# A change to a kernel

A Trainium2 kernel in raw Bass. Each change is traced through the code before it is run; then its result is given, and at the end why.

## The inputs

From the reference program:

~~~python
kernel_name = 'mk_adaln_ffn_d2_seqx_r8_36c87a'
~~~

The reference program's inputs, by name, type and shape:

~~~text
x: float32 [128, 32, 256]
itok_B_0_7: int32 [128]
L0_cond_weights: float32 [8, 32, 32]
L0_ffn_Wg: float32 [256, 4]
L0_ffn_bg: float32 [4]
L0_ffn_W1: float32 [4, 256, 1024]
L0_ffn_W2: float32 [4, 1024, 256]
L1_cond_Wg: float32 [256, 1024]
L1_cond_Wu: float32 [256, 1024]
L1_cond_Wd: float32 [1024, 256]
L1_cond_Ag: float32 [8, 256, 16]
L1_cond_Bg: float32 [8, 16, 1024]
L1_cond_Au: float32 [8, 256, 16]
L1_cond_Bu: float32 [8, 16, 1024]
L1_cond_Ad: float32 [8, 1024, 16]
L1_cond_Bd: float32 [8, 16, 256]
L1_ffn_weight: float32 [256, 256]
L1_ffn_scale_weight: float32 [256]
L1_ffn_bias: float32 [256]
~~~

## The kernel

This version passes the check below. Parts that the changes do not touch are left out, as marked.

~~~python
import concourse.bass as bass
from concourse import mybir
from contextlib import ExitStack
import numpy as np
P = 128
# ... lines 6 to 11 stand in the diff
BT = 512
GB = BT // P
NB0, NB1 = E * CAP // BT, TOK // BT
NAD = 8
C = 2
SB = BT // 32
# ... lines 18 to 20 left out
SEARCH_STEPS, SEARCH_BITS = 10, 3
HIGH_STEPS, LOW_BITS = 5, 15
CAND = 2 ** SEARCH_BITS - 1
SUMS = 4
RANK = 16
PAIR = 2
ROWB = 2 * HID
ROWP = D + E
# ... lines 29 to 31 left out
F2_COLS = {"cols": 9, "iota": P, "before": P, "restart": 2 * E * G, "behind": E * G, "gate_b": E,
           "scale": D, "out_bias": KD, "steps": HIGH_STEPS * CAND}
I_COLS = {"subj": G, "sample": TOK // 32}
def shape_constants():
# ... lines 36 to 38 left out
    return {
# ... lines 40 to 47 left out
        "steps": np.broadcast_to(np.concatenate([np.arange(1, CAND + 1) * 2.0 ** (SEARCH_BITS * (HIGH_STEPS - 1 - i))
                                                 for i in range(HIGH_STEPS)]).astype(np.float32), (P, CAND * HIGH_STEPS)),
        "behind": np.broadcast_to(np.repeat(np.arange(E - 1, -1, -1, dtype=np.float32), G), (P, E * G)),
    }
def adaln_moe_lora(nc, A, outT):
    f32, f32r, bf16 = mybir.dt.float32, mybir.dt.float32r, mybir.dt.bfloat16
    i32, u32, i16 = mybir.dt.int32, mybir.dt.uint32, mybir.dt.int16
    ALU, ACT, AX = mybir.AluOpType, mybir.ActivationFunctionType, mybir.AxisListType
# ... lines 56 to 60 left out
    with ctx:
        offset_of = {}
        cursor = [(nc.sbuf_base + 63) // 64 * 64]
        def sb(name, shape, dt):
            t = nc.alloc_sbuf_tensor_at(name, shape, dt, offset=cursor[0])
            offset_of[name] = cursor[0]
            cursor[0] += (int(np.prod(shape[1:])) * (2 if dt == bf16 else 4) + 31) // 32 * 32
            assert cursor[0] <= nc.sbuf_usable_end, (name, cursor[0])
            return t
        def two(name, shape):
            return sb(name + "_hi", shape, f32r), sb(name + "_lo", shape, f32r)
        def sem(name):
            return ctx.enter_context(nc.semaphore(name))
# ... lines 74 to 82 left out
        ident, iota, before, restart = vf["ident"], vf2["iota"], vf2["before"], vf2["restart"]
        cols, out_bias, gate_b, wf_scale = vf2["cols"], vf2["out_bias"], vf2["gate_b"], vf2["scale"]
# ... lines 85 to 87 left out
        steps = vf2["steps"].rearrange("p (i j) -> p i j", j=CAND)
# ... lines 89 to 129 left out
        w1, w2 = two("w1", [P, KD, HID]), two("w2", [P, KH, D])
        w1_raw, w2_raw = sb("w1_raw", [P, KD, HID], f32), sb("w2_raw", [P, KH, D], f32)
# ... lines 132 to 146 left out
        y_sb = [sb(f"y_sb{i}", [P, GB, D], f32) for i in range(2)]
        top_at = cursor[0]
        raw_wd, raw_bd = sb("raw_wd", [P, KH, D], f32), sb("raw_bd", [P, 1, D], f32)
# ... lines 150 to 152 left out
        bd_pair = [sb(f"bd_pair{i}", [P, 2, D], f32r) for i in range(2)]
# ... lines 154 to 156 left out
        wdT = sb("wdT", [P, KD, HID], f32)
# ... lines 158 to 170 left out
        goes_is, sample_id = sb("goes_is", [P, P], bf16), sb("sample_id", [P, P], bf16)
        pair_prod = sb("pair_prod", [P, NB1 * 2, NAD], f32)
        assert cursor[0] <= late_at
        cursor[0] = hid_at
        bdT = sb("bdT", [P, KD, P], f32)
# ... lines 176 to 194 stand in the diff
        before_b, ones_b = sb("before_b", [P, P], bf16), sb("ones_b", [P, P], bf16)
        score = sb("score", [P, E, G], f32)
        t_eg = [sb(f"t_eg{i}", [P, E, G], f32) for i in range(2)]
        above = sb("above", [P, E, 2, G], bf16)
# ... lines 199 to 201 left out
        thr_high, thr_bits = sb("thr_high", [P, E], i32), sb("thr_bits", [P, E], i32)
# ... lines 203 to 206 left out
        x1_first, x1T_first = sb("x1_first", [P, GB, D], f32), sb("x1T_first", [P, KD, BT], f32)
        first_id, slot_f = sb("first_id", [P, SB, 32], f32), sb("slot_f", [P, GB], f32)
        assert cursor[0] <= offset_of["xs1_hi"]
        cursor[0] = offset_of["w1_raw"]
        pick = sb("pick", [P, GB, BT], f32r)
        y_last = two("y_last", [P, GB, D])
        assert cursor[0] <= offset_of["pos_r"]
        cursor[0] = work_at
        x1_sb = [sb(f"x1_sb{i}", [P, GB, D], f32) for i in range(2)]
# ... lines 216 to 223 left out
        prod = [[sb(f"prod{j}_{i}", [P, BT], f32) for i in range(2)] for j in range(2)]
# ... lines 225 to 228 left out
        bank = [ctx.enter_context(nc.psum_tensor(f"bank{i}", [P, BT], f32)) for i in range(8)]
        def y_at(b, q):
            if b == NB0 - 1:
                return bank[4 + q][:, 0:D]
            return bank[2 + 2 * (b % 2) + q // 2][:, (q % 2) * D:(q % 2 + 1) * D]
# ... lines 234 to 238 left out
        fold_w_in, raw0_in, raw1_in, wg_in = sem("fold_w_in"), sem("raw0_in"), sem("raw1_in"), sem("wg_in")
        flat_out = sem("flat_out")
        x1_init, spare_out = sem("x1_init"), sem("spare_out")
        zeroed = sem("zeroed")
# ... lines 243 to 255 stand in the diff
        gathered, scattered = [sem(f"gathered{i}") for i in range(GB)], sem("scattered")
        up0, gelu0, hid0, down0 = sem("up0"), sem("gelu0"), sem("hid0"), sem("down0")
        xsT, xs_hi, xs_lo = sem("xsT"), sem("xs_hi"), sem("xs_lo")
        y_out = sem("y_out")
# ... lines 260 to 276 left out
        def pieces(t):
            n = max(1, 1024 // t.shape[2])
            return [slice(a, min(a + n, t.shape[1])) for a in range(0, t.shape[1], n)]
# ... lines 280 to 283 left out
        SPLITS1 = [*(p for r, w in ((wg_raw, wg), (wu_raw, wu)) for k in range(KD) for p in halves(r, *w, k)),
                   *rows_of(a_raw[:, 0:KD, :], *ag, KD), *rows_of(a_raw[:, KD:2 * KD, :], *au, KD),
                   *halves(b_raw[:, :, 0:HID], *bg, 0), *halves(b_raw[:, :, HID:2 * HID], *bu, 0),
                   *rows_of(raw_wd, *wd, 2), *rows_of(raw_bd, *bd, 1)]
# ... lines 288 to 301 stand in the diff
            n = BT // 2 if b in (0, NB0 - 1) else BT
            return b, s % KH, part, slice(part * n, (part + 1) * n), slice(0, n)
# ... lines 304 to 311 stand in the diff
        def last_stores(queue, side):
            t, n = NB1 - 1, SB // 4
            mine = [[(2 * j + side) * n + i for i in range(n)] for j in range(2)]
            to = [[queue.value_load(sample_at[0:1, t * SB + i:t * SB + i + 1], min_val=0, max_val=TOK // 32 - 1) for i in half]
                  for half in mine]
            for j in range(2):
                queue.wait_ge(out_ev, KD * (NB1 + j))
                for i, s_ in zip(mine[j], to[j]):
                    queue.dma_start(out_v[:, :, bass.ds(s_, 1), :], out_sb[1][:, :, i * 32:(i + 1) * 32].unsqueeze(2)
# ... lines 321 to 323 left out
        def _(sp):
# ... lines 325 to 332 left out
            for i in range(8):
                sp.dma_start(x_sb[:, i * GB:(i + 1) * GB, 0:D], x_v[:, i * GB:(i + 1) * GB, :]).then_inc(x_in[i], 16)
            sp.wait_ge(x_in[5], 16)
            def load_w1(e):
                sp.dma_start(w1_raw[:, :, :], A["L0_ffn_W1"][e].rearrange("(k p) n -> p k n", p=P)).then_inc(raw0_in, 16)
# ... lines 338 to 341 left out
            for dst, src in ((wfT, A["wfT"]), (wdT, A["wdT"]), (bdT, A["bdT"])):
                sp.dma_start(dst[:, :, :], src.rearrange("(k p) n -> p k n", p=P)).then_inc(fold_w_in, 16)
            sp.wait_ge(zeroed, 2)
            for rows, n in ((x1_rows, D), (flat_rows, ROWP)):
# ... lines 346 to 365 left out
            for e in range(1, E):
                if e == 1:
                    sp.wait_ge(lo0, LO_ALL)
# ... lines 369 to 379 left out
            for i, part in enumerate(b_all):
                sp.dma_start(b_rows[i * P:(i + 1) * P, :], part[:, 0, 0:ROWB].bitcast(f32)).then_inc(b_out, 16)
                sp.dma_start(bd_rows[i * P:(i + 1) * P, :], part[:, 0, ROWB:].bitcast(f32)).then_inc(b_out, 16)
            for t in range(NB1 - 1):
                sp.wait_ge(out_ev, KD * (t + 1))
                for i in range(SB):
                    s_ = sp.value_load(sample_at[0:1, t * SB + i:t * SB + i + 1], min_val=0, max_val=TOK // 32 - 1)
                    sp.dma_start(out_v[:, :, bass.ds(s_, 1), :], out_sb[t % 2][:, :, i * 32:(i + 1) * 32].unsqueeze(2)
# ... lines 388 to 392 left out
        def _(pool):
# ... lines 394 to 398 left out
            pool.tensor_copy(mix[96:128, :, 96:128], mix_row[96:128, :, :]).then_inc(mixed, 1)
# ... lines 400 to 410 left out
            def scatter(b):
                e, half = b // 2, b % 2
                if b:
                    pool.wait_ge(scattered, 16 * GB * b)
                for q in range(GB):
                    pool.wait_ge(y_out, GB * b + q + 1)
                    pool.indirect_dma_start(
# ... lines 418 to 423 stand in the diff
            for b in range(NB0):
                if b + 1 < NB0:
                    gather(b + 1)
                if b == 1:
# ... lines 428 to 474 left out
        def _(act):
# ... lines 476 to 482 left out
            for q in range(4):
                act.wait_ge(z_mm, q + 1)
                act.activation(zT[:, q, :], bank[q][:, 0:2 * P], ACT.Copy).then_inc(z_ev, 1)
            act.wait_ge(mix_rows, 1)
            act.wait_ge(zeroed, 3)
            for j in range(3):
                r = slice(32 * j, 32 * j + 32)
                act.activation(mix[r, :, r], mix_row[r, :, :], ACT.Copy).then_inc(mixed, 1)
# ... lines 491 to 493 left out
            for n in range(ITEMS - 1):
# ... lines 495 to 508 left out
                if n in (ROWS_FIRST + 3, ROWS_FIRST + 5):
# ... lines 510 to 512 left out
                    act.activation(w1[0][:, k, :], w1_raw[:, k, :], ACT.Copy).then_inc(hi0, 1)
                if n == G - 1:
                    act.wait_ge(raw0_in, 32)
                    for a in pieces(w2_raw):
                        act.activation(w2[0][:, a, :], w2_raw[:, a, :], ACT.Copy).then_inc(hi0, 1)
# ... lines 518 to 527 left out
            def slot_scales(b):
                act.activation(slot_p[:, b // 2, b % 2 * GB:(b % 2 + 1) * GB], xg[:, :, D + b // 2], ACT.Copy).then_inc(slot_in, 1)
# ... lines 530 to 547 left out
            def adapter_column(t, par, i):
                at_ = act.value_load(pair_at[0:1, bass.ds(2 * t + i, 1)], min_val=0, max_val=P - RANK)
# ... lines 550 to 557 left out
            act.activation(raw_bd[:, 0, :], bank[(ITEMS - 1) % 4][:, 0:D], ACT.Copy).then_inc(item_ev, 1)
            first_hi(1)
            for s in range(STEPS0):
                b, h, part, _, n = step0(s)
# ... lines 562 to 593 left out
                if b % 2 and b < NB0 - 1:
# ... lines 595 to 597 left out
                    act.activation(w1[0][:, :, hc], w1_raw[:, :, hc], ACT.Copy).then_inc(nw_hi, 1)
# ... lines 599 to 604 left out
            def adapter_columns(t, par, done):
                act.wait_ge(*done)
# ... lines 607 to 657 left out
        def _(dve):
            n_chain = 0
            def link(ins):
                nonlocal n_chain
                n_chain += 1
                ins.then_inc(chain, 1)
                dve.wait_ge(chain, n_chain)
            def over(ap, n):
                return ap.unsqueeze(len(ap.shape)).to_broadcast(list(ap.shape) + [n])
# ... lines 667 to 672 left out
            def z_masked(q):
                dve.wait_ge(z_tr, q + 1)
                src = bank[4 + q % 2][:, 0:2 * P].rearrange("p (g r) -> p g r", r=32)[:, :, 0:E]
                dve.tensor_tensor(z_own[:, :, q * G:(q + 1) * G].rearrange("p a (g e) -> p a g e", e=E),
                                  src.unsqueeze(1).to_broadcast([P, NAD, 8, E]),
                                  over(subj_mask[:, :, q * 8:(q + 1) * 8], E), ALU.mult).then_inc(z_in, 1)
# ... lines 679 to 687 left out
            dve.memset(ones_b[:, :], 1.0).then_inc(mix_rows, 1)
# ... lines 689 to 696 left out
            dve.wait_ge(logit_mm, 4)
            link(dve.tensor_tensor(logit[:, :, :].rearrange("p e g -> p g e"), bank[6][:, 0:P].rearrange("p (g e) -> p g e", e=E),
                                   gate_b.unsqueeze(1).to_broadcast([P, G, E]), ALU.add))
            def done(ins):
                nonlocal n_chain
                n_chain += 1
                ins.then_inc(chain, 1)
                return n_chain
# ... lines 705 to 710 left out
            dve.wait_ge(chain, i)
# ... lines 712 to 718 left out
            dve.wait_ge(chain, ge)
            ranked_ = rank_add(1)
            dve.wait_ge(chain, i)
            i = done(dve.tensor_tensor(m2[:, :], neg[:, :], rest_[:, :], ALU.max))
            dve.wait_ge(chain, ranked_)
            ranked_ = rank_subtract(1)
            dve.wait_ge(chain, i)
            i = done(dve.tensor_tensor(neg[:, :], m2[:, :], m1[:, :], ALU.subtract))
            dve.wait_ge(chain, ranked_)
            ranked_ = rank_add(2)
            dve.wait_ge(chain, i)
            i = done(dve.tensor_scalar(neg[:, :], neg[:, :], -87.0, None, ALU.max))
            dve.wait_ge(chain, ranked_)
            ranked_ = rank_subtract(2)
            dve.wait_ge(chain, i)
            i = done(dve.tensor_scalar(n_f[:, :], neg[:, :], LOG2E, MAGIC + 127.0, ALU.mult, ALU.add))
            dve.wait_ge(chain, ranked_)
            ranked_ = rank_add(3)
            dve.wait_ge(chain, i)
            i = done(dve.tensor_scalar(p1[:, :], n_f[:, :], -(MAGIC + 127.0), None, ALU.add))
            dve.tensor_scalar(n_i[:, :].bitcast(u32), n_f[:, :].bitcast(u32), 23, None, ALU.logical_shift_left)
            dve.wait_ge(chain, ranked_)
            ranked_ = rank_subtract(3)
            dve.wait_ge(chain, i)
            i = done(dve.scalar_tensor_tensor(r_[:, :], p1[:, :], -LN2_HI, neg[:, :], ALU.mult, ALU.add))
            dve.wait_ge(chain, ranked_)
            dve.tensor_scalar(unused[:, :, :], rank[:, :, :], 2.0, None, ALU.is_ge)
            dve.wait_ge(chain, i)
# ... lines 747 to 753 left out
            dve.scalar_tensor_tensor(t_eg[0][:, :, :], rank[:, :, :], 0.0,
                                     p1[:, :].unsqueeze(1).to_broadcast([P, E, G]), ALU.is_equal, ALU.mult)
            link(dve.tensor_tensor(p2[:, :], t_[:, :], p1[:, :], ALU.mult))
            link(dve.scalar_tensor_tensor(t_eg[1][:, :, :], rank[:, :, :], 1.0,
                                          p2[:, :].unsqueeze(1).to_broadcast([P, E, G]), ALU.is_equal, ALU.mult))
            dve.tensor_tensor(prob[:, :, :], t_eg[0][:, :, :], t_eg[1][:, :, :], ALU.add).then_inc(prob_in, 1)
            dve.wait_ge(prob_in, 1)
# ... lines 761 to 809 stand in the diff
                flat = lambda t: t[:, es, :, :].rearrange("p e a g -> p (e a g)")
                link(dve.tensor_tensor_scan(flat(incl), restart[:, 0:n * 2 * G], counts[:, 1, cs], 0.0, ALU.mult, ALU.add))
# ... lines 812 to 829 stand in the diff
                n = G // parts
                i = done(dve.tensor_tensor(onehot_q[:, g, :, :], pos_q[:, e, g, :].unsqueeze(2).to_broadcast([P, n, Q2, C]),
                                           iota_q[:, :, :].unsqueeze(1).to_broadcast([P, n, Q2, C]), ALU.is_equal))
                dve.tensor_tensor(onehot_r[:, g, :].rearrange("p g (r c) -> p g r c", c=C),
                                  pos_r[:, e, g, :].unsqueeze(2).to_broadcast([P, n, R2 // C, C]),
                                  iota_b[:, 0:R2].rearrange("p (r c) -> p r c", c=C).unsqueeze(1).to_broadcast([P, n, R2 // C, C]),
                                  ALU.is_equal)
                dve.wait_ge(chain, i)
                dve.tensor_tensor(slotted[:, g, :, :], onehot_q[:, g, :, :],
                                  vals[:, g, :].unsqueeze(2).to_broadcast([P, n, Q2, C]), ALU.mult).then_inc(route_in, 1)
            def route_read(e):
# ... lines 841 to 843 left out
                link(dve.scalar_tensor_tensor(route_t[:, 0, :], routed[:, :, 1], float(P), routed[:, :, 0], ALU.mult, ALU.add))
                dve.scalar_tensor_tensor(slot_row[:, e, :], route_t[:, 0, :], -1.0 * P, route_t[:, 1, :], ALU.add, ALU.add
                                         ).then_inc(route_out, 1)
            for part in range(4):
                route_make(0, part)
            route_read(0)
            def first_lo(c):
                dve.wait_ge(xs_hi, c + 1)
                hi, lo = (t[:, :, c * P:(c + 1) * P] for t in xs[0])
                dve.tensor_tensor(lo, bank[FIRST_BANKS[c]][:, 0:KD * P].rearrange("p (k n) -> p k n", k=KD), hi.bitcast(f32),
                                  ALU.subtract).then_inc(xs_lo, 1)
            def first_w2_lo(i):
                a = pieces(w2_raw)[i]
                dve.wait_ge(hi0, KD + i + 1)
                dve.tensor_tensor(w2[1][:, a, :], w2_raw[:, a, :], w2[0][:, a, :].bitcast(f32), ALU.subtract).then_inc(lo0, 1)
            def slots_lo(b, k, src):
                dve.wait_ge(xs_hi, parts_before(b) + k + 1)
                hi, lo = xs[b % 2]
                dve.tensor_tensor(lo[:, k, :], src[:, :], hi[:, k, :].bitcast(f32), ALU.subtract).then_inc(xs_lo, 1)
            n_new = 0
            def new_lo(lo, hi, r, done):
# ... lines 865 to 867 left out
                dve.tensor_tensor(lo, r, hi.bitcast(f32), ALU.subtract).then_inc(done, 1)
# ... lines 869 to 906 left out
            def sample_goes():
# ... lines 908 to 910 left out
                link(dve.tensor_reduce(goes_to[:, :], off_at[:, :], AX.X, ALU.add))
                link(dve.tensor_scalar(goes_to[:, :], goes_to[:, :], sample_rank[:, :], 1.0 / NAD, ALU.add, ALU.mult))
                link(dve.tensor_copy(sample_id[:, :], cols[:, 0:1].to_broadcast([P, P])))
                dve.tensor_scalar(goes_is[:, :], iota, goes_to[:, :], None, ALU.is_equal).then_inc(placed, 1)
            def pair_rows():
                link(dve.tensor_tensor(pair_prod[:, :, :], pair_is[:, :, :, :].rearrange("p t i a -> p (t i) a"),
                                       adapter_id.unsqueeze(1).to_broadcast([P, NB1 * 2, NAD]), ALU.mult))
                link(dve.tensor_reduce(pair_id[:, :, :].rearrange("p t i -> p (t i)"), pair_prod[:, :, :], AX.X, ALU.add))
                link(dve.tensor_scalar(pair_at[:, :], pair_id[:, :, :].rearrange("p t i -> p (t i)"), float(RANK), None, ALU.mult))
                link(dve.tensor_tensor(b_row_f[:, 0, :], pair_id[:, :, 1], pair_id[:, :, 0], ALU.subtract))
                link(dve.scalar_tensor_tensor(b_row_f[:, 1, :], b_row_f[:, 0, :], cols[:, 3:4], pair_id[:, :, 0], ALU.mult, ALU.add))
                dve.tensor_scalar(b_row[:, :], b_row_f[:, 1, :], float(RANK), cols[:, 5:6], ALU.mult, ALU.add)
                dve.tensor_scalar(bd_row[:, 0, 0:NB1 - 1], b_row_f[:, 1, 0:NB1 - 1], float(RANK), cols[:, 8:9], ALU.mult, ALU.add)
                for i in range(2):
                    last = dve.tensor_scalar(bd_row[:, i, NB1 - 1:], b_row_f[:, 1, NB1 - 1:], float(RANK), cols[:, 6 + i:7 + i],
# ... lines 926 to 928 left out
                link(dve.scalar_tensor_tensor(mask_t, iota[:, 0:SB].unsqueeze(1).to_broadcast([P, NB1, SB]), float(NAD),
                                              over(fill8[:, :], SB), ALU.mult, ALU.is_lt))
                dve.tensor_scalar(adapter_mask[:, :], adapter_mask[:, :], cols[:, 4:5], cols[:, 3:4], ALU.mult, ALU.add
                                  ).then_inc(packed_in, 1)
            def sample_rows():
                dve.wait_ge(ids_mm, 1)
                dve.tensor_copy(sample_at[:, :], bank[2][:, 0:P]).then_inc(ids_in, 1)
                for b4 in range(4):
                    r = slice(32 * b4, 32 * b4 + 32)
                    dve.tensor_scalar(x1_row[r, :], bank[2][r, 0:P].rearrange("p (j b) -> p j b", b=4)[:, :, b4], 32.0,
                                      cols[r, 2:3], ALU.mult, ALU.add).then_inc(ids_in, 1)
            def first_tokens():
                dve.wait_ge(ids_in, 5)
                dve.tensor_copy(slot_f[:, :], slot_row[:, E - 1, GB:2 * GB])
                link(dve.scalar_tensor_tensor(first_id[:, :, :], over(sample_at[:, 0:SB], 32), 32.0,
                                              iota[:, 0:32].unsqueeze(1).to_broadcast([P, SB, 32]), ALU.mult, ALU.add))
            def picked(q):
                dve.tensor_scalar(pick[:, q, :], first_id[:, :, :].rearrange("p s n -> p (s n)"), slot_f[:, q:q + 1], None,
                                  ALU.is_equal).then_inc(pick_in, 1)
            def last_lo(q):
# ... lines 949 to 955 stand in the diff
            first_w2_lo(1)
            for s in range(STEPS0):
                b, h, part, _, n = step0(s)
                hi, lo = hid[s % 4]
                dve.wait_ge(gelu0, s + 1)
                dve.tensor_tensor(lo[:, n], hf[s % 2][:, n], hi[:, n].bitcast(f32), ALU.subtract).then_inc(hid0, 1)
                if s in (1, 2):
# ... lines 963 to 968 stand in the diff
                    if h == 1:
                        dve.wait_ge(route_mm, b + 1)
                    route_make(b + 1, h - 1)
                if b < E - 1 and h == 7 and (b or part):
                    route_read(b + 1)
                if s in SPLIT_STEPS:
                    i = SPLIT_STEPS.index(s)
                    dve.wait_ge(hi1, i + 1)
                    dve.tensor_tensor(SPLITS1[i][2], SPLITS1[i][0], SPLITS1[i][1].bitcast(f32), ALU.subtract).then_inc(lo1, 1)
                if b % 2 and b < NB0 - 1:
                    hc = slice(h * P, (h + 1) * P)
                    new_lo(w1[1][:, :, hc], w1[0][:, :, hc], w1_raw[:, :, hc], w1_new)
# ... lines 981 to 986 left out
                if s in PLAN_STEPS:
                    i = PLAN_STEPS.index(s)
# ... lines 989 to 1005 left out
            def masked(dst, src, t, r=slice(None), at_=0, n=SB):
# ... lines 1007 to 1009 left out
            def x1_low(par, n, k, src):
                dve.wait_ge(x1_act, n)
                dve.tensor_tensor(x1s[par][1][:, k, :], src, x1s[par][0][:, k, :].bitcast(f32),
                                  ALU.subtract).then_inc(x1_lo, 1)
# ... lines 1014 to 1016 left out
            def first_u():
# ... lines 1018 to 1021 left out
                dve.tensor_tensor(ug[0][64:96, :], um[0:32, :], ug[0][0:32, :].bitcast(f32), ALU.subtract).then_inc(u_lo, 1)
                dve.tensor_copy(uu[0][0:32, :], um[32:64, :])
                dve.wait_ge(uu_hi, 1)
                dve.tensor_tensor(uu[0][64:96, :], um[32:64, :], uu[0][32:64, :].bitcast(f32), ALU.subtract).then_inc(uu_first, 1)
            def u_low(t, par):
                for j, u in enumerate((ug[par], uu[par])):
                    dve.wait_ge(u_hi, 2 * t + j)
                    dve.tensor_tensor(u[64:96, :], um[32 * j:32 * j + 32, :], u[32 * j:32 * j + 32, :].bitcast(f32),
                                      ALU.subtract).then_inc(u_lo, 1)
            def finish_v(t):
                dve.wait_ge(v_mm, t + 1)
                dve.tensor_copy(v_sum[32:64, :], bank[6][0:32, :]).then_inc(v_add, 1)
                for i in range(1, 4):
                    r, to = slice(32 * i, 32 * i + 32), slice(32 * i + 32, 32 * i + 64) if i < 3 else slice(0, 32)
                    dve.wait_ge(v_add, 4 * t + i)
                    dve.tensor_tensor(v_sum[to, :], bank[6][r, :], v_sum[r, :], ALU.add).then_inc(v_add, 1)
                dve.wait_ge(v_add, 4 * t + 4)
                masked(vm, v_sum, t, slice(0, 32)).then_inc(v_ev, 1)
# ... lines 1040 to 1043 left out
                dve.tensor_tensor(vm_hi[32:64, :], vm[0:32, :], vm_hi[0:32, :].bitcast(f32), ALU.subtract).then_inc(v_lo, 1)
            def finish_last_v():
                dve.wait_ge(v_mm, NB1)
                for j in range(2):
                    c = slice(j * BT // 2, (j + 1) * BT // 2)
                    masked(vm, bank[6], NB1 - 1, at_=j * SB // 2, n=SB // 2).then_inc(v_ev, 1)
# ... lines 1050 to 1052 left out
                    dve.tensor_tensor(vs[:, c], vm[:, c], vm_hi[:, c].bitcast(f32), ALU.subtract).then_inc(v_lo, 1)
# ... lines 1054 to 1068 left out
            def steps1(t, par, pair, first, last):
                for h in range(KH):
# ... lines 1071 to 1087 left out
                    dve.tensor_tensor(hid1[h % 4][1][:, :], prod[par][h][:, :], hid1[h % 4][0][:, :].bitcast(f32),
                                      ALU.subtract).then_inc(hid1_s, 1)
# ... lines 1090 to 1118 left out
        def _(pe):
# ... lines 1120 to 1136 left out
            def logits(q):
# ... lines 1138 to 1143 left out
                last.then_inc(logit_mm, 1)
            def z_by_token(q):
# ... lines 1146 to 1148 left out
                for c in range(2):
                    last = pe.transpose(bank[4 + q % 2][:, c * P:(c + 1) * P], zT[:, q, c * P:(c + 1) * P], ident)
# ... lines 1151 to 1158 left out
            pe.wait_ge(mixed, 4)
            def item(n):
# ... lines 1161 to 1167 left out
                if n < G:
                    if n % GB == 0:
                        pe.wait_ge(x_in[n // GB], 16)
                    last = pe.matmul(out[:, 0:D], mix[:, n, :], x_sb[:, n, 0:D], start=True, stop=True)
                else:
                    for k in range(KD):
                        last = pe.matmul(out[:, 0:D], bdT[:, k, :], wfT_s[:, k, :], start=k == 0, stop=k == KD - 1)
                last.then_inc(item_mm, 1)
            def fold_half(n, a):
                if n == G:
                    pe.wait_ge(fold_in, 1)
# ... lines 1179 to 1181 left out
                for k in range(KD):
                    last = pe.matmul(bank[n % 4][:, a * D:(a + 1) * D], wdT[:, k, h * P:(h + 1) * P], wfT_s[:, k, :],
                                     start=k == 0, stop=k == KD - 1)
                if a:
                    last.then_inc(item_mm, 1)
# ... lines 1187 to 1205 stand in the diff
            pe.matmul(bank[5][:, 2 * E * G:4 * E * G], ones_b[:, :], marks, start=True, stop=True).then_inc(ranked, 1)
            for n in range(G, G + FOLDS_FIRST):
                item(n)
            def keep_busy(n, into, parts):
                for _ in range(n):
                    pe.matmul(into[:, :], parts[0][:, 0, 0:P], parts[0][:, 0, 0:BT], start=True, stop=True)
# ... lines 1212 to 1222 left out
            def slots_transposed(b, k, into):
                pe.wait_ge(xs_lo, parts_before(b) + k)
                for c in range(GB):
                    pe.wait_ge(gathered[c], 16 * (b + 1))
                    last = pe.transpose(into[:, c * P:(c + 1) * P].bitcast(f32r), xg[:, c, k * P:(k + 1) * P].bitcast(f32r), ident_r[:, :])
# ... lines 1228 to 1232 left out
            pe.wait_ge(hi0, KD)
# ... lines 1234 to 1244 left out
            pe.wait_ge(lo0, LO_W1)
# ... lines 1246 to 1254 left out
            def down(s, split=False):
                b, h, part, _, n = step0(s)
                if s == 0:
                    pe.wait_ge(lo0, LO_ALL)
# ... lines 1259 to 1271 left out
            for s in range(STEPS0):
                b, h, part, c, n = step0(s)
# ... lines 1274 to 1279 left out
                if s in (0, KH):
                    pe.wait_ge(xs_hi, 2 * part + 2)
                if s == KH:
                    pe.wait_ge(xs_lo, 2 * part + 2)
# ... lines 1284 to 1317 left out
            def low_rank_down(t, par, steps):
                pe.wait_ge(prod1, KH * t + steps[-1] + 1)
                for h in steps:
                    r = slice(32 * (h % 4), 32 * (h % 4) + 32)
                    last = pe.matmul(bank[6][r, :], ad_pair[par][:, h, :], prod[par][h][:, :], start=h < 4, stop=h >= 4,
                                     skip_group_check=True, tile_position=(0, 32 * (h % 4)))
                if steps[-1] == KH - 1:
                    last.then_inc(v_mm, 1)
            def low_rank(par):
                for k in range(KD):
                    a = a_pair[par][:, k, :, :].rearrange("p a r -> p (a r)")
                    pe.matmul(bank[7][:, :], a, x1s[par][0][:, k, :], start=k == 0, stop=False, skip_group_check=True)
                    last = pe.matmul(bank[7][0:64, :], a[:, 0:64], x1s[par][1][:, k, :], start=False, stop=k == KD - 1,
                                     skip_group_check=True)
# ... lines 1332 to 1345 left out
            def pair_half(par, pair, i, u, out, h, done, t):
# ... lines 1347 to 1357 left out
                pe.matmul(out[:, :], b_pair[par][:, i * HID + h * P:i * HID + (h + 1) * P], u[:, :], start=False, stop=True,
                          skip_group_check=True).then_inc(done, 1)
# ... lines 1360 to 1391 left out
            def finish(t, par, pair):
# ... lines 1393 to 1396 left out
                for k in range(KD):
                    last = pe.matmul(bank[4 + k][:, :], bd_pair[par][:, 0, k * P:(k + 1) * P], vm_hi[:, :], start=False, stop=True,
                                     skip_group_check=True)
# ... lines 1400 to 1447 left out
            def first_lo(h):
                hc = slice(h * P, (h + 1) * P)
                for i, (w_hi, _) in enumerate((wg, wu)):
                    for k in range(KD):
                        pe.matmul(bank[2 * i + h][:, :], w_hi[:, k, hc], x1s[0][1][:, k, :], start=False, stop=False,
                                  skip_group_check=True)
# ... lines 1454 to 1526 left out
~~~

## The check

Each version is built for the chip and then run in the instruction-level simulator with its race detector on. The run must end, and the outputs must be finite and agree with the reference within bounds. A version can fail by a data race, a semaphore race, a deadlock, NaN or inf, wrong values, a read of memory that it has not written, or a refusal by the build. The simulator fills memory that was never written with NaN and refuses most reads of bytes that still belong to an earlier tile.

## Change 1, to the kernel above

~~~diff
--- before.py
+++ after.py
@@ -6,6 +6,7 @@
 TOK, D, HID = 4096, 256, 1024
 G = TOK // P
 E, CAP = 4, 1024
+EH = E // 2
 Q = CAP // P
 R2, Q2 = P // 2, 2 * CAP // P
 KD, KH = D // P, HID // P
@@ -176,19 +177,20 @@
         wfT = sb("wfT", [P, KD, D], f32)
         wfT_s = sb("wfT_s", [P, KD, D], f32)
         subj_mask = sb("subj_mask", [P, NAD, G], f32)
-        zT, logitT = sb("zT", [P, 4, 2 * P], f32), sb("logitT", [P, P], f32)
+        zT = sb("zT", [P, 4, 2 * P], f32)
         logit = sb("logit", [P, E, G], f32)
         top2, low2 = sb("top2", [P, 2, G], f32), sb("low2", [P, 2, G], f32)
         is_ge = [sb(f"is_ge{i}", [P, E - 1 - i, G], f32) for i in range(E - 1)]
         rank, unused = sb("rank", [P, E, G], f32), sb("unused", [P, E, G], f32)
         t_g = [sb(f"t_g{i}", [P, G], f32) for i in range(10)]
         prob = sb("prob", [P, E, G], f32)
-        key, cand = sb("key", [P, G, E], i16), sb("cand", [P, CAND, E], i16)
-        passed = sb("passed", [P, CAND, G, E], bf16)
-        passed_n = sb("passed_n", [P, E, CAND], f32)
+        key = [sb(f"key{i}", [P, G, EH], i16) for i in range(2)]
+        cand = [sb(f"cand{i}", [P, CAND, EH], i16) for i in range(2)]
+        passed = [sb(f"passed{i}", [P, CAND, G, EH], bf16) for i in range(2)]
+        passed_n = [sb(f"passed_n{i}", [P, EH, CAND], f32) for i in range(2)]
         kept = [[sb(f"kept{i}{j}", [P, E, CAND + 1], f32) for j in range(2)] for i in range(2)]
         high_key, low_key = sb("high_key", [P, E, G], i32), sb("low_key", [P, E, G], i32)
-        key_f = sb("key_f", [P, 2, G, E], f32)
+        key_f = [sb(f"key_f{i}", [P, 2, G, EH], f32) for i in range(2)]
         assert cursor[0] <= y_sb_at, (cursor[0], y_sb_at)
         cursor[0] = y_sb_at
         zeros, subj_f = sb("zeros", [P, ROWP], f32), sb("subj_f", [P, G], f32)
@@ -243,13 +245,13 @@
         z_mm, z_ev, z_tr, z_in, blocks_in = sem("z_mm"), sem("z_ev"), sem("z_tr"), sem("z_in"), sem("blocks_in")
         mix_rows, mixed = sem("mix_rows"), sem("mixed")
         prob_in, rows_in, slot_in = sem("prob_in"), sem("rows_in"), sem("slot_in")
-        logit_mm, logit_ev, logit_tr = sem("logit_mm"), sem("logit_ev"), sem("logit_tr")
+        logit_mm = sem("logit_mm")
         fold_in, item_mm, item_ev = sem("fold_in"), sem("item_mm"), sem("item_ev")
         ident_in = sem("ident_in")
         hi0, lo0 = sem("hi0"), sem("lo0")
         hi1, lo1 = sem("hi1"), sem("lo1")
         chain = sem("chain")
-        asked, counted = sem("asked"), sem("counted")
+        asked, counted = sem("asked"), [sem("counted_low"), sem("counted_high")]
         ranks_in, ranked = sem("ranks_in"), sem("ranked")
         vals_in = sem("vals_in")
         route_in, route_mm, route_out = sem("route_in"), sem("route_mm"), sem("route_out")
@@ -288,14 +290,12 @@
         SPLIT_STEPS = [*range(13, 17), *range(21, 25), 29, 30, 31, *range(32, 38), 42, 43]
         assert len(SPLITS1) == len(SPLIT_STEPS)
         ITEMS = G + KH // 2 + 1
-        ROWS_FIRST, WF_STEP = 12, 8
-        ASKED = slice(0, 20), slice(20, G)
-        IDLE_STEPS = [2] * SEARCH_STEPS
+        ROWS_FIRST = 12
         ROW_STEPS = [2] * SEARCH_STEPS
         assert ROWS_FIRST + sum(ROW_STEPS) == G and len(ROW_STEPS) == SEARCH_STEPS
         LAST0 = KH * NB0
         STEPS0 = LAST0 + 2 * KH
-        MAKE_STEPS = (4, 6, 8, 10)
+        MAKE_STEPS = (6, 8, 10, 12)
         def step0(s):
             b = min(max(s // KH - 1, 0), NB0 - 1)
             part = int(KH <= s < 2 * KH or s >= LAST0 + KH)
@@ -304,8 +304,7 @@
         PLAN_STEPS = [*range(5 * KH + 2, 6 * KH + 2), *range(7 * KH, 8 * KH)]
         WAIT_ROWS, FOLDS_FIRST = 2, 2
         FIRST_BANKS = (6, 7, 4, 5)
-        LO_STEPS = (4, 5, 6, 7)
-        LO_W1, LO_ALL = len(LO_STEPS), len(LO_STEPS) + 2
+        LO_W1, LO_ALL = 2 * KD, 2 * KD + 2
         def parts_before(b):
             return GB + KD * (b - 1) if b else 0
         out_v = outT.rearrange("k p (s n) -> p k s n", n=32)
@@ -418,6 +417,10 @@
                         out=x1_rows[:, :],
                         out_offset=bass.IndirectOffsetOnAxis(ap=slot_row[:, e, half * GB + q:half * GB + q + 1], axis=0),
                         in_=y_sb[half][:, q, :], in_offset=None, compute_op=ALU.add).then_inc(scattered, 16)
+            pool.wait_ge(mixed, 4)
+            pool.wait_ge(fold_w_in, 48)
+            pool.tensor_tensor(wfT_s[:, :, :], wfT[:, :, :], wf_scale.unsqueeze(1).to_broadcast([P, KD, D]),
+                               ALU.mult).then_inc(fold_in, 1)
             pool.wait_ge(flat_out, 128)
             pool.wait_ge(spare_out, 32)
             gather(0)
@@ -761,49 +764,77 @@
             by_e = lambda t: t.rearrange("p e g -> p g e")
             link(dve.tensor_scalar(high_key[:, :, :].bitcast(u32), prob[:, :, :].bitcast(u32), LOW_BITS, None, ALU.logical_shift_right))
             dve.tensor_scalar(low_key[:, :, :].bitcast(u32), prob[:, :, :].bitcast(u32), 2 ** LOW_BITS - 1, None, ALU.bitwise_and)
-            link(dve.scalar_tensor_tensor(key[:, :, :], by_e(unused[:, :, :]), -100.0, by_e(high_key[:, :, :]), ALU.mult, ALU.add))
-            counts = bank[7][:, 0:E * CAND * SUMS].rearrange("p (j g e) -> p e j g", e=E, j=CAND)
+            halves_e = [slice(0, EH), slice(EH, E)]
+            for hf_, es in enumerate(halves_e):
+                keyed = done(dve.scalar_tensor_tensor(key[hf_][:, :, :], by_e(unused[:, es, :]), -100.0, by_e(high_key[:, es, :]),
+                                                      ALU.mult, ALU.add))
+            def step_kept(i):
+                return kept[i >= HIGH_STEPS][i % 2]
+            def found(hf_):
+                return kept[0][HIGH_STEPS % 2][:, halves_e[hf_], CAND]
+            def sums(i, hf_):
+                dve.wait_ge(counted[hf_], i + 1)
+                counts = bank[(7, 5)[hf_]][:, 0:EH * CAND * SUMS].rearrange("p (j g e) -> p e j g", e=EH, j=CAND)
+                return done(dve.tensor_reduce(passed_n[hf_][:, :, :], counts, AX.X, ALU.add))
+            def met(i, hf_, summed):
+                dve.wait_ge(chain, summed)
+                return done(dve.scalar_tensor_tensor(step_kept(i)[:, halves_e[hf_], 0:CAND], passed_n[hf_][:, :, :], float(CAP),
+                                                     cand[hf_][:, :, :].rearrange("p j e -> p e j"), ALU.is_ge, ALU.mult))
+            def best(i, hf_, met_):
+                dve.wait_ge(chain, met_)
+                es = halves_e[hf_]
+                to = thr_bits[:, es] if i == SEARCH_STEPS - 1 else kept[i >= HIGH_STEPS][(i + 1) % 2][:, es, CAND]
+                return done(dve.tensor_reduce(to, step_kept(i)[:, es, :], AX.X, ALU.max))
+            def next_cand(i, hf_, best_):
+                dve.wait_ge(chain, best_)
+                return done(dve.tensor_tensor(cand[hf_][:, :, :],
+                                              step_kept(i)[:, halves_e[hf_], CAND].unsqueeze(1).to_broadcast([P, CAND, EH]),
+                                              over(steps[:, i % HIGH_STEPS, :], EH), ALU.add))
+            def ask(hf_, ready):
+                dve.wait_ge(chain, ready)
+                dve.tensor_tensor(passed[hf_][:, :, :, :], key[hf_][:, :, :].unsqueeze(1).to_broadcast([P, CAND, G, EH]),
+                                  cand[hf_][:, :, :].unsqueeze(2).to_broadcast([P, CAND, G, EH]), ALU.is_ge).then_inc(asked, 1)
+            def low_keys(best_):
+                for hf_ in range(2):
+                    dve.wait_ge(chain, best_[hf_])
+                    last = done(dve.tensor_tensor(key_f[hf_][:, 0, :, :], key[hf_][:, :, :],
+                                                  found(hf_).unsqueeze(1).to_broadcast([P, G, EH]), ALU.subtract))
+                for hf_ in range(2):
+                    dve.wait_ge(chain, last - 1 + hf_)
+                    done(dve.scalar_tensor_tensor(key_f[hf_][:, 1, :, :], key_f[hf_][:, 0, :, :], 2.0 ** LOW_BITS,
+                                                  by_e(low_key[:, halves_e[hf_], :]), ALU.mult, ALU.add))
+                for hf_ in range(2):
+                    dve.wait_ge(chain, last + 1 + hf_)
+                    done(dve.tensor_scalar(key[hf_][:, :, :], key_f[hf_][:, 1, :, :], 0.0, 2.0 ** LOW_BITS - 1, ALU.max, ALU.min))
+            first = next_cand(0, 0, keyed - 1)
+            second = next_cand(0, 1, keyed)
             for i in range(SEARCH_STEPS):
-                high = i < HIGH_STEPS
-                now, then = kept[not high][i % 2], kept[not high][(i + 1) % 2]
-                step = steps[:, i % HIGH_STEPS, :]
-                if i == HIGH_STEPS:
-                    found = kept[0][HIGH_STEPS % 2][:, :, CAND]
-                    link(dve.tensor_tensor(key_f[:, 0, :, :], key[:, :, :], found.unsqueeze(1).to_broadcast([P, G, E]), ALU.subtract))
-                    link(dve.scalar_tensor_tensor(key_f[:, 1, :, :], key_f[:, 0, :, :], 2.0 ** LOW_BITS, by_e(low_key[:, :, :]),
-                                                  ALU.mult, ALU.add))
-                    done(dve.tensor_scalar(key[:, :, :], key_f[:, 1, :, :], 0.0, 2.0 ** LOW_BITS - 1, ALU.max, ALU.min))
-                link(dve.tensor_tensor(cand[:, :, :], now[:, :, CAND].unsqueeze(1).to_broadcast([P, CAND, E]), over(step, E), ALU.add))
-                for g in ASKED:
-                    n = g.stop - g.start
-                    dve.tensor_tensor(passed[:, :, g, :], key[:, g, :].unsqueeze(1).to_broadcast([P, CAND, n, E]),
-                                      cand[:, :, :].unsqueeze(2).to_broadcast([P, CAND, n, E]), ALU.is_ge).then_inc(asked, 1)
+                ask(0, first)
+                ask(1, second)
                 if i == 0:
                     done(dve.tensor_tensor(score[:, :, :], prob[:, :, :], unused[:, :, :], ALU.subtract))
                 if i == HIGH_STEPS:
-                    done(dve.tensor_scalar(thr_high[:, :], found, 2.0 ** LOW_BITS, None, ALU.mult))
-                if i == WF_STEP:
-                    dve.wait_ge(fold_w_in, 48)
-                    dve.tensor_tensor(wfT_s[:, :, :], wfT[:, :, :], wf_scale.unsqueeze(1).to_broadcast([P, KD, D]),
-                                      ALU.mult).then_inc(fold_in, 1)
-                if i in LO_STEPS:
-                    k, at_ = LO_STEPS.index(i) // 2, LO_STEPS.index(i) % 2 * HID // 2
-                    dve.wait_ge(hi0, k + 1)
-                    dve.tensor_tensor(w1[1][:, k, at_:at_ + HID // 2], w1_raw[:, k, at_:at_ + HID // 2],
-                                      w1[0][:, k, at_:at_ + HID // 2].bitcast(f32), ALU.subtract).then_inc(lo0, 1)
-                dve.wait_ge(counted, i + 1)
-                link(dve.tensor_reduce(passed_n[:, :, :], counts, AX.X, ALU.add))
-                link(dve.scalar_tensor_tensor(now[:, :, 0:CAND], passed_n[:, :, :], float(CAP), cand[:, :, :].rearrange("p j e -> p e j"),
-                                              ALU.is_ge, ALU.mult))
-                if i < SEARCH_STEPS - 1:
-                    link(dve.tensor_reduce(then[:, :, CAND], now[:, :, :], AX.X, ALU.max))
-            link(dve.tensor_reduce(thr_bits[:, :], now[:, :, :], AX.X, ALU.max))
+                    done(dve.tensor_scalar(thr_high[:, :], kept[0][HIGH_STEPS % 2][:, :, CAND], 2.0 ** LOW_BITS, None, ALU.mult))
+                first = met(i, 0, sums(i, 0))
+                second = sums(i, 1)
+                first = best(i, 0, first)
+                second = met(i, 1, second)
+                if i + 1 in (HIGH_STEPS, SEARCH_STEPS):
+                    second = best(i, 1, second)
+                    if i + 1 == HIGH_STEPS:
+                        low_keys((first, second))
+                        first = next_cand(i + 1, 0, first)
+                        second = next_cand(i + 1, 1, second)
+                else:
+                    first = next_cand(i + 1, 0, first)
+                    second = next_cand(i + 1, 1, best(i, 1, second))
+            dve.wait_ge(chain, second)
             link(dve.tensor_tensor(thr[:, :].bitcast(i32), thr_high[:, :], thr_bits[:, :], ALU.bitwise_or))
             thr_b = over(thr[:, :], G)
             dve.tensor_tensor(above[:, :, 0, :], score[:, :, :], thr_b, ALU.is_gt)
             dve.tensor_tensor(above[:, :, 1, :], score[:, :, :], thr_b, ALU.is_equal).then_inc(ranks_in, 1)
             dve.wait_ge(ranked, 1)
-            def places(es):
+            def prefixes(es):
                 cs = slice(es.start * 2 * G, es.stop * 2 * G)
                 n = es.stop - es.start
                 counts = bank[5][:, :].rearrange("p (i c) -> p i c", i=2)
@@ -812,18 +843,22 @@
                 link(dve.tensor_tensor(flat(prefix), flat(incl), counts[:, 1, cs], ALU.subtract))
                 dve.tensor_scalar(need[:, es], incl[:, es, 0, G - 1], -1.0, float(CAP), ALU.mult, ALU.add)
                 link(dve.tensor_tensor(flat(prefix), flat(prefix), counts[:, 0, cs], ALU.add))
+            def chosen(es):
                 need_b = over(need[:, es], G)
                 dve.tensor_tensor(t_eg[1][:, es, :], prefix[:, es, 1, :], need_b, ALU.min)
                 link(dve.tensor_tensor(t_eg[0][:, es, :], prefix[:, es, 1, :], need_b, ALU.is_lt))
                 dve.tensor_tensor(pos_i[0][:, es, :], t_eg[1][:, es, :], prefix[:, es, 0, :], ALU.add)
                 link(dve.tensor_tensor(t_eg[0][:, es, :], t_eg[0][:, es, :], above[:, es, 1, :], ALU.mult))
+            def quarters(es):
                 dve.tensor_scalar(pos_i[1][:, es, :], pos_i[0][:, es, :], 6, None, ALU.logical_shift_right)
                 link(dve.tensor_tensor(t_eg[0][:, es, :], t_eg[0][:, es, :], above[:, es, 0, :], ALU.add))
                 dve.tensor_scalar(pos_i[0][:, es, :], pos_i[0][:, es, :], R2 - 1, None, ALU.bitwise_and)
                 link(dve.tensor_scalar(t_eg[0][:, es, :], t_eg[0][:, es, :], -64.0, 64.0, ALU.mult, ALU.add))
+            def positions(es):
                 dve.tensor_copy(pos_r[:, es, :, :], over(pos_i[0][:, es, :], C))
                 link(dve.tensor_tensor(pos_q[:, es, :, :], over(pos_i[1][:, es, :], C), over(t_eg[0][:, es, :], C), ALU.add))
-            places(slice(0, 1))
+            for part_of in (prefixes, chosen, quarters, positions):
+                part_of(slice(0, 1))
             dve.wait_ge(vals_in, 1)
             def route_make(e, part, parts=4):
                 g = slice(part * G // parts, (part + 1) * G // parts)
@@ -949,7 +984,13 @@
                 dve.wait_ge(y_hi, q + 1)
                 dve.scalar_tensor_tensor(y_last[1][:, q, :], y_at(NB0 - 1, q), slot_p[:, E - 1, GB + q:GB + q + 1],
                                          y_last[0][:, q, :].bitcast(f32), ALU.mult, ALU.subtract).then_inc(y_lo, 1)
-            places(slice(1, E))
+            later = slice(1, E)
+            prefixes(later)
+            for k in range(KD):
+                dve.wait_ge(hi0, k + 1)
+                for at_ in range(0, HID, HID // 2):
+                    dve.tensor_tensor(w1[1][:, k, at_:at_ + HID // 2], w1_raw[:, k, at_:at_ + HID // 2],
+                                      w1[0][:, k, at_:at_ + HID // 2].bitcast(f32), ALU.subtract).then_inc(lo0, 1)
             first_w2_lo(0)
             for c in range(2):
                 first_lo(c)
@@ -963,6 +1004,12 @@
                     first_lo(s + 1)
                 if h in (4, 6) and b + 1 < NB0 and (b or part):
                     slots_lo(b + 1, (4, 6).index(h), bank[6])
+                if s == 3:
+                    chosen(later)
+                if s == 4:
+                    quarters(later)
+                if s == 5:
+                    positions(later)
                 if s in MAKE_STEPS:
                     route_make(1, MAKE_STEPS.index(s))
                 if 0 < b < E - 1 and 1 <= h < 5:
@@ -1187,19 +1234,15 @@
             for n in range(ROWS_FIRST):
                 item(n)
             for i in range(SEARCH_STEPS):
-                for part, asked_g in enumerate(ASKED):
-                    pe.wait_ge(asked, 2 * i + part + 1)
-                    for at_ in range(asked_g.start, asked_g.stop, SUMS):
-                        g = slice(at_, at_ + SUMS)
-                        last = pe.matmul(bank[7][:, 0:E * CAND * SUMS], ones_b[:, :],
-                                         passed[:, :, g, :].rearrange("p j g e -> p j (g e)"),
-                                         start=at_ == 0, stop=at_ == G - SUMS,
-                                         skip_group_check=True)
-                last.then_inc(counted, 1)
+                for hf_, into in enumerate((bank[7], bank[5])):
+                    pe.wait_ge(asked, 2 * i + hf_ + 1)
+                    for at_ in range(0, G, SUMS):
+                        last = pe.matmul(into[:, 0:EH * CAND * SUMS], ones_b[:, :],
+                                         passed[hf_][:, :, at_:at_ + SUMS, :].rearrange("p j g e -> p j (g e)"),
+                                         start=at_ == 0, stop=at_ == G - SUMS, skip_group_check=True)
+                    last.then_inc(counted[hf_], 1)
                 for n in range(ROWS_FIRST + sum(ROW_STEPS[:i]), ROWS_FIRST + sum(ROW_STEPS[:i + 1])):
                     item(n)
-                for _ in range(IDLE_STEPS[i]):
-                    pe.matmul(bank[4][:, 0:P], ones_b[:, :], before_b[:, :], start=True, stop=True)
             pe.wait_ge(ranks_in, 1)
             marks = above[:, :, :, :].rearrange("p e a g -> p (e a g)")
             pe.matmul(bank[5][:, 0:2 * E * G], before_b[:, :], marks, start=True, stop=True)
~~~

### Trace

1. The diff, hunk by hunk.
- `EH = 2` is added.
- `logitT` goes; `key`, `cand`, `passed`, `passed_n`, `key_f` become pairs of half size.
- `logit_ev` and `logit_tr` go; `counted` becomes two semaphores.
- `WF_STEP`, `ASKED`, `IDLE_STEPS`, `LO_STEPS` go; `MAKE_STEPS` becomes (6, 8, 10, 12); `LO_W1, LO_ALL` are rewritten.
- GpSimd takes over the `wfT_s` product, behind `mixed` 4 and `fold_w_in` 48, incrementing `fold_in`.
- The VectorE search is split into two interleaved halves, on `bank[7]` and `bank[5]`.
- `places` is cut into `prefixes`, `chosen`, `quarters`, `positions`.
- The `w1[1]` subtracts move behind `prefixes(later)`; the other three parts move to s = 3, 4, 5.
- TensorE counts per half; the idle matmuls into `bank[4]` go.

2. Constants and space. KD = 2, so `LO_W1` = 4 and `LO_ALL` = 6, as before. The moved loop gives 2 x 2 = 4 increments of `lo0`, ahead of `first_w2_lo(0)` and `first_w2_lo(1)`. The half buffers add a little padding, and `logitT` frees 512 bytes, so the area shrinks. Whether an unprinted line still names `logitT`, `logit_ev` or `logit_tr` cannot be seen; the printed `logit` add uses only `logit_mm` and `bank[6]`.

3. GpSimd product. All three operands are fp32 in SBUF, so no PSUM access arises. `fold_w_in` 48 covers the three loads. The reader waits in `fold_half` with `pe.wait_ge(fold_in, 1)` at n = G. The `gather(0)` that follows does not touch `wfT_s` in any printed line. `mixed` 4 includes ScalarE's copies and GpSimd's own, all issued earlier, so no cycle forms. `wf_scale` lies in the constants, whose load waits are left out.

4. Chain numbers, trip 0. Let K be `n_chain` after the `high_key` link. The keys are K+1, K+2. `next_cand(0,0)` waits K+1 and is K+3; `next_cand(0,1)` waits K+2 and is K+4. The unlinked `low_key` write precedes K+1 and is first read in `low_keys`. `ask(0)` waits K+3 and `ask(1)` waits K+4, covering `key` and `cand`. `score` is K+5. Then come `sums(0)` K+6, `met(0)` K+7 (waits K+6), `sums(1)` K+8, `best(0)` K+9 (waits K+7), `met(1)` K+10 (waits K+8). In the else branch `next_cand(1,0)` is K+11 (waits K+9), `best(1)` K+12 (waits K+10), `next_cand(1,1)` K+13 (waits K+12). Each read waits on its writer's number.

5. Overwrites in a middle trip. `next_cand(i+1,0)` rewrites `cand[0]`, read by `met(i,0)`, whose number `best` waited for. `next_cand(i+1,1)` waits on `best(1)`, which waited on `met(1)`. `sums(i+1,h)` rewrites `passed_n[h]` behind the same waits. `ask(h)` rewrites `passed[h]`, read by TensorE in trip i, and `sums(i,h)` waited `counted[h]` i+1. In the other direction TensorE rewrites `bank[7]` after `asked` 2(i+1)+1, which follows `sums(i,0)`, waited for by `met`. `bank[5]` goes the same way through `asked` 2(i+1)+2. The increments of `asked` still number two a trip.

6. Trip 4, the switch to low keys. With `best(4,0)` = a, `met(4,1)` = a+1 and `best(4,1)` = a+2. Both write `kept[0][1][:, es, CAND]`, which is `found`. In `low_keys` the subtracts wait a and a+2 and are a+3, a+4 = `last`. The second loop waits `last - 1` and `last`, giving a+5, a+6. The third waits `last + 1` = a+5 and `last + 2` = a+6, giving a+7, a+8, the writes of `key[0]` and `key[1]`.

Is the new `key` visible to `ask`? `next_cand(5,0)` waits only a, yet it reads `kept[1][1][:, :, CAND]`, the untouched start value, and is a+9; `next_cand(5,1)` is a+10. `ask(0)` waits a+9 and `ask(1)` a+10. `chain` is a count fed by VectorE alone; the Trainium skill, "PSUM — Partial Sum Buffer", gives that queue as strict FIFO with updates firing on completion. A count of a+9 therefore takes in a+7 and a+8. `cand[1]` was last read by `met` at a+1, covered by the wait on a+2.

7. Trips 5 to 9. `thr_high` reads both halves of `found`, finished long before. `step_kept(5)` is `kept[1][1]`, and `best(5)` writes `kept[1][0][:, es, CAND]`, which `next_cand(6)` reads, matching the old `now` and `then`. At i = 9, `best` writes `thr_bits[:, es]`; `dve.wait_ge(chain, second)` waits on the later of the two before the `bitwise_or`.

8. PSUM groups and layout. Each group has 8 matmuls, at_ = 0 to 28, `start` on the first, 2 x 7 x 4 = 56 columns. The moving operand is j by (g e) with g e contiguous, 8 elements, and the reduce view `(j g e) -> e j g` gives g = 4. The two groups have separate banks.

9. Is `bank[5]` free during the search? `z_masked(q)` reads `bank[4 + q % 2]`; it is defined ahead of the `logit` add, and its calls are left out. On VectorE the linked `logit` add and the first `asked` increment come after that stretch, and TensorE's first write waits `asked` 2. Items use `bank[n % 4]`. The rank matmuls into `bank[5]` wait `ranks_in`, which follows `sums(9,1)` through the chain. Both use `start=True`, so stale bits play no part.

10. Removed blocks. The idle matmuls carried no wait and no increment. The `fold_w_in` wait moved to GpSimd, and TensorE inherits it through `fold_in` before reading `wdT`. The `hi0` waits moved with the subtracts. Does the later `lo0` close a cycle? TensorE waits `lo0` 4 after the route matmuls; VectorE reaches the subtracts after `route_read(0)`, needing only `hi0` 1 and 2 from ScalarE's item loop. SP's next `w1_raw` load waits `lo0` at `LO_ALL`.

11. Deferred parts. `prefixes(later)` holds all reads of `bank[5]` and stays in place. `chosen`, `quarters`, `positions` each end in a `link`, and `route_make(1)` begins at s = 6, after `positions` at s = 5. Its last part, at s = 12, precedes `route_read(1)` at s = 15 (b = 0, part = 1, h = 7). TensorE's position for the route matmul of expert 1 is left out; its `route_in` wait now clears two steps later.

12. Aliasing of the deferred buffers. `t_eg` and `above` are allocated after `cursor[0] = y_sb_at`, and now stay live to s = 4. Could `y_sb[0]` be written first? By `step0`, block 0 spans s = 0 to 15, and its down matmuls accumulate over h up to 7, so even part 0 needs `hid0` 8, which VectorE increments at s = 7, after the links at s = 3 to 5. The allocation of `prefix`, `need` and `pos_i` is left out, and so are the writers of `y_sb`.

13. Weighing. No printed line gives a fault. The riskiest new accesses are the read of the rewritten `key` in trip 5, closed by `dve.wait_ge(chain, ready)` at a+9, and the late use of `t_eg` and `above` in the `y_sb` area, closed by the `hid0` increment at s = 7. The remaining risk sits in unprinted lines, around `bank[5]`, the aliased area and the route matmul for expert 1. The forecast is a pass.

Verdict before the run: it passes the check (chance of passing: 77 in 100).

### Result

The version passed the check. It also gave the right result on a Trainium2 chip.

## Why change 1 passed

A near version failed with a data race:

~~~text
RaceCondition: Serialization hazard (Pool instruction with Q7 core 0 reading SBUF partitions 96-111 then Pool instruction with Q7 core 6 reading SBUF partitions 96-111): the earlier instruction is Pool instruction #8 and engine Pool is only synchronized with Pool instructions through #7 when the current instruction issues; two Q7 cores both reading, or both writing, the same 16 SBUF partitions at the same time can corrupt data and hang the Pool engine (seen on trn2 hardware). Make the Pool engine wait for the earlier instruction's completion before it issues the current one.
Earlier instruction:
[cut]
~~~

From that version to this one:

~~~diff
--- before.py
+++ after.py
@@ -418,4 +418,5 @@
                         out_offset=bass.IndirectOffsetOnAxis(ap=slot_row[:, e, half * GB + q:half * GB + q + 1], axis=0),
                         in_=y_sb[half][:, q, :], in_offset=None, compute_op=ALU.add).then_inc(scattered, 16)
+            pool.wait_ge(mixed, 4)
             pool.wait_ge(fold_w_in, 48)
             pool.tensor_tensor(wfT_s[:, :, :], wfT[:, :, :], wf_scale.unsqueeze(1).to_broadcast([P, KD, D]),
~~~

The easiest place to break was the product moved to GpSimd, `pool.tensor_tensor(wfT_s[:, :, :], wfT[:, :, :], ...)`, which covers all 128 partitions. Earlier on the same queue stands `pool.tensor_copy(mix[96:128, :, 96:128], mix_row[96:128, :, :]).then_inc(mixed, 1)`.

The Trainium skill, "GPSIMD Engine Reference", states that consecutive Pool instructions are no barrier between the Q7 cores. It describes a stale read after another core's write. The deciding rule, that two cores must not both read the same 16 partitions at once, comes from the message.

The near version lacks `pool.wait_ge(mixed, 4)` and fails with core 0, then core 6, reading partitions 96-111. The printed text is cut before naming the pair. It is likely the copy, which starts at partition 96, and the product, where core 6 serves partitions 96-111. The remaining wait, `fold_w_in` 48, counts only DMA loads.

The printed increments of `mixed` are ScalarE's three copies and GpSimd's one, so 4 requires the copy's completion before the product issues. The kernel before the change ran this product on VectorE, so the pair did not exist. The near version on a chip: not run.

The trace in hindsight. Step 3 saw `mixed` 4 but tested it only for a cycle; it did not find that the wait keeps two Q7 cores off partitions 96-111. Steps 4 to 7 carried the forecast, and their chain numbers recount correctly.

Step 2 is false in "add a little padding": `sb` rounds each buffer up to 32 bytes, and every pair takes as much as the single buffer did (`cand` 64 + 64 against 128, for example), so only the 512 bytes of `logitT` change the area.

Step 12 is false in "now stay live to s = 4": that holds for `above`, but `positions(later)` still reads `t_eg[0]` at s = 5. Its bound, `hid0` 8 at s = 7, comes after that read too.

Steps 2, 3, 9, 11 and 12 rested partly on left-out lines. The build settles the removed names. The run settles, for the check, `bank[5]`, the `y_sb` aliasing and the expert 1 route wait.

To carry over. When an instruction is moved onto GpSimd, find the previous GpSimd instruction, compare the partitions both touch even on unrelated tensors, and check that a wait on the earlier one's completion semaphore stands between them.
